# Moving the two row normalisations of the last attention group from GpSimd to ScalarE, with reciprocal roots left on GpSimd

A Trainium2 kernel in raw Bass, reviewed for correctness before it was run.

## The reference

~~~python
import numpy as np
import jax
import jax.numpy as jnp
def _softmax(x, axis=-1):
    return jax.nn.softmax(x, axis=axis)
def _gelu(x):
    return jax.nn.gelu(x, approximate=True)
def _silu(x):
    return jax.nn.silu(x)
def _sigmoid(x):
    return jax.nn.sigmoid(x)
def _layernorm(x, axis=-1, eps=1e-05):
    m = jnp.mean(x, axis=axis, keepdims=True)
    v = jnp.var(x, axis=axis, keepdims=True)
    return (x - m) / jnp.sqrt(v + eps)
def _scatter_add(tgt, idx, src, axis=0):
    return tgt.at[idx].add(src)
def _segment_sum(src, seg, n):
    return jax.ops.segment_sum(src, seg, n)
kernel_name = 'mk_sandwich_d1_jaxref_r8_ff4c01'
def setup_inputs(seed: int=0):
    np.random.seed(seed)
    _w = jnp.asarray
    def _L0_attn_setup():
        import jax, jax.numpy as jnp
        import numpy as np
        B, S, EMB = (2, 256, 512)
        NHEADS, KVHEADS, HEAD_D = (32, 8, 128)
        SPLITS = (NHEADS * HEAD_D, KVHEADS * HEAD_D, KVHEADS * HEAD_D)
        key = jax.random.key(seed)
        k1, k2, k3 = jax.random.split(key, 3)
        q = jax.random.normal(k1, (B, S, EMB), dtype=jnp.float32)
        w_qkv = jax.random.normal(k2, (sum(SPLITS), EMB), dtype=jnp.float32) * 0.02
        w_dense = jax.random.normal(k3, (EMB, NHEADS * HEAD_D), dtype=jnp.float32) * 0.02
        return {'q': q, 'w_qkv': w_qkv, 'w_dense': w_dense}
    _L0_attn_in = _L0_attn_setup()
    def _L0_ffn_setup():
        import jax, jax.numpy as jnp
        import numpy as np
        BS = 128
        FP8_MAX = 448.0
        def act_quant(x):
            T, K = x.shape
            xb = x.reshape(T, K // BS, BS)
            amax = jnp.max(jnp.abs(xb), axis=-1)
            scale = amax / FP8_MAX + 1e-12
            xq = (xb / scale[:, :, None]).reshape(T, K)
            return (xq, scale)
        def linear_dsv3(x, wq, w_scale):
            T, K = x.shape
            N = wq.shape[0]
            xq, xs = act_quant(x)
            xdq = (xq.reshape(T, K // BS, BS) * xs[:, :, None]).reshape(T, K)
            wdq = (wq.reshape(N // BS, BS, K // BS, BS) * w_scale[:, None, :, None]).reshape(N, K)
            return xdq @ wdq.T
        key = jax.random.key(seed)
        ks = jax.random.split(key, 4)
        DIM, INTER = (512, 1792)
        def make_qweight(k, n, m):
            w = jax.random.normal(k, (n, m), dtype=jnp.float32) * 0.02
            wb = w.reshape(n // BS, BS, m // BS, BS)
            amax = jnp.max(jnp.abs(wb), axis=(1, 3))
            scale = amax / FP8_MAX + 1e-12
            wq = (wb / scale[:, None, :, None]).reshape(n, m)
            return (wq, scale)
        x = jax.random.normal(ks[0], (2, 128, DIM), dtype=jnp.float32)
        w1, w1_scale = make_qweight(ks[1], INTER, DIM)
        w3, w3_scale = make_qweight(ks[2], INTER, DIM)
        w2, w2_scale = make_qweight(ks[3], DIM, INTER)
        return {'x': x, 'w1': w1, 'w1_scale': w1_scale, 'w3': w3, 'w3_scale': w3_scale, 'w2': w2, 'w2_scale': w2_scale}
    _L0_ffn_in = _L0_ffn_setup()
    _d = {'L0_attn_q': _L0_attn_in['q'], 'L0_attn_w_qkv': _L0_attn_in['w_qkv'], 'L0_attn_w_dense': _L0_attn_in['w_dense'], 'L0_ffn_w1': _L0_ffn_in['w1'], 'L0_ffn_w1_scale': _L0_ffn_in['w1_scale'], 'L0_ffn_w3': _L0_ffn_in['w3'], 'L0_ffn_w3_scale': _L0_ffn_in['w3_scale'], 'L0_ffn_w2': _L0_ffn_in['w2'], 'L0_ffn_w2_scale': _L0_ffn_in['w2_scale']}
    _x0 = _d['L0_attn_q']
    _d['L0_attn_q'] = jax.random.normal(jax.random.fold_in(jax.random.key(seed), 1), (1, 1024, 512), dtype=_x0.dtype)
    del _x0
    return _d
def reference(L0_attn_q, L0_attn_w_qkv, L0_attn_w_dense, L0_ffn_w1, L0_ffn_w1_scale, L0_ffn_w3, L0_ffn_w3_scale, L0_ffn_w2, L0_ffn_w2_scale):
    def _L0_attn_ref(q, w_qkv, w_dense):
        import jax, jax.numpy as jnp
        import numpy as np
        B, S, EMB = (2, 256, 512)
        NHEADS, KVHEADS, HEAD_D = (32, 8, 128)
        SPLITS = (NHEADS * HEAD_D, KVHEADS * HEAD_D, KVHEADS * HEAD_D)
        Bq, Sq, _ = q.shape
        qkv = q @ w_qkv.T
        qs, ks, vs = jnp.split(qkv, np.cumsum(SPLITS)[:-1], axis=-1)
        G = NHEADS // KVHEADS
        qh = qs.reshape(Bq, Sq, KVHEADS, G, HEAD_D)
        kh = ks.reshape(Bq, Sq, KVHEADS, HEAD_D)
        vh = vs.reshape(Bq, Sq, KVHEADS, HEAD_D)
        scale = 1.0 / jnp.sqrt(jnp.float32(HEAD_D))
        scores = jnp.einsum('bskgd,btkd->bkgst', qh, kh) * scale
        causal = jnp.tril(jnp.ones((Sq, Sq), dtype=bool))
        scores = jnp.where(causal, scores, jnp.finfo(scores.dtype).min)
        probs = jax.nn.softmax(scores, axis=-1)
        attn = jnp.einsum('bkgst,btkd->bskgd', probs, vh)
        attn = attn.reshape(Bq, Sq, NHEADS * HEAD_D)
        return attn @ w_dense.T
    def _L0_ffn_ref(x, w1, w1_scale, w3, w3_scale, w2, w2_scale):
        import jax, jax.numpy as jnp
        import numpy as np
        BS = 128
        FP8_MAX = 448.0
        def act_quant(x):
            T, K = x.shape
            xb = x.reshape(T, K // BS, BS)
            amax = jnp.max(jnp.abs(xb), axis=-1)
            scale = amax / FP8_MAX + 1e-12
            xq = (xb / scale[:, :, None]).reshape(T, K)
            return (xq, scale)
        def linear_dsv3(x, wq, w_scale):
            T, K = x.shape
            N = wq.shape[0]
            xq, xs = act_quant(x)
            xdq = (xq.reshape(T, K // BS, BS) * xs[:, :, None]).reshape(T, K)
            wdq = (wq.reshape(N // BS, BS, K // BS, BS) * w_scale[:, None, :, None]).reshape(N, K)
            return xdq @ wdq.T
        B, S, D = x.shape
        xf = x.reshape(-1, D)
        g = linear_dsv3(xf, w1, w1_scale)
        u = linear_dsv3(xf, w3, w3_scale)
        h = jax.nn.silu(g) * u
        y = linear_dsv3(h, w2, w2_scale)
        return y.reshape(B, S, D)
    x = L0_attn_q
    x = x + _layernorm(_L0_attn_ref(_layernorm(x, axis=-1), L0_attn_w_qkv, L0_attn_w_dense), axis=-1)
    x = x + _layernorm(_L0_ffn_ref(_layernorm(x, axis=-1), L0_ffn_w1, L0_ffn_w1_scale, L0_ffn_w3, L0_ffn_w3_scale, L0_ffn_w2, L0_ffn_w2_scale), axis=-1)
    return x
_drawn_inputs = setup_inputs
def setup_inputs(seed=0):
    import zlib
    import numpy as np
    out = dict(_drawn_inputs(seed))
    spreads = {}
    factors = {}
    for name, (base, spread) in spreads.items():
        noise = np.random.default_rng([zlib.crc32(name.encode()), seed]).standard_normal(out[name].shape)
        drawn = base * np.exp(spread * noise) if base else spread * noise
        out[name] = jnp.asarray(drawn.astype(out[name].dtype))
    for name, factor in factors.items():
        out[name] = (out[name] * factor).astype(out[name].dtype)
    return out
~~~

## The kernel before

This version passed the check below.

Parts that the change does not touch are left out, as marked.

~~~python
from contextlib import ExitStack
import concourse.bass as bass
from concourse import mybir
F32 = mybir.dt.float32
F32R = mybir.dt.float32r
ALU = mybir.AluOpType
ACT = mybir.ActivationFunctionType
AXX = mybir.AxisListType.X
P = 128
BANK = 512
NEG = -1.0e38
EPS = 1e-5
FP8_MAX = 448.0
SCALE_FLOOR = 1e-12
def sandwich_kernel(nc, x, w_attn, w_dense, w_up, w_down, s_up, s_down, out):
    S, D = x.shape
    G = w_attn.shape[0]
    KT = D // P
    WC = w_attn.shape[3]
    HG = WC // P - 2
    NT = S // P
    NH = S // BANK
    C = w_up.shape[0]
    CW = w_up.shape[3] // 2
    CB = CW // P
    SCALE = float(P) ** -0.5
    K_COL, V_COL = HG * P, (HG + 1) * P
    TPB = BANK // P
    assert D == BANK and HG == TPB and HG * P == D and C % 2 == 1 and 2 * CW == BANK and NH == 2
    ORDER = [t for a in range(NT // 2) for t in (a, NT - 1 - a)]
    def p_banks(s):
        return (ORDER[s] + TPB) // TPB
    def step_items(s, last):
        items, following, two = [], s < NT - 1, p_banks(s) == 2
        shares = [[], [0], [1], [2, 3]]
        for h in range(HG):
            items.append(("P", s, 0, h))
            if following:
                items.append(("S", s + 1, h))
            elif h == 0 and not last:
                items.append(("K", 0))
            if following and h >= 1:
                items.append(("E", s + 1, h - 1))
            if s >= 1:
                items += [("Y", s - 1, head) for head in shares[h]]
        if last and not following:
            items.append(("W", KT))
        if two:
            items.append(("P", s, 1, 0))
            if following:
                items.append(("E", s + 1, HG - 1))
            elif not last:
                items.append(("Q", 0, 0))
            items += [("P", s, 1, 1), ("PV", s, 0), ("P", s, 1, 2), ("PV", s, 1), ("P", s, 1, 3)]
        elif following:
            items.append(("E", s + 1, HG - 1))
        if s >= 1:
            items.append(("A", s - 1))
        if last:
            if 1 <= s <= KT:
                items.append(("W", s - 1))
            items += [(kind, s - lag) for kind, lag in (("stat_y", 1), ("residual", 2), ("scales", 3), ("norm_y", 1),
                                                        ("norm_x1", 2), ("quantise", 3)) if s >= lag]
        items += [("PV", s, j) for j in range(2 if two else 0, ORDER[s] + 1)]
        items.append(("O", s))
        if not last and 1 <= s <= KT:
            items.append(("W", s - 1))
        return items
    ENDING = [("K", 1), ("S", 0, 0), ("VT", 1), ("S", 0, 1), ("Q", 1, 0), ("V", 1), ("S", 0, 2), ("S", 0, 3),
              ("E", 0, 0), ("E", 0, 1), ("Q", 1, 1), ("E", 0, 2), ("E", 0, 3), ("Q", 1, 2), ("Q", 1, 3)]
    PROLOGUE = [*(("X", i) for i in range(TPB)), ("K", 0), ("X", 4), ("Q", 0, 0), ("X", 5), ("VT", 0), ("X", 6),
                ("Q", 0, 1), ("X", 7), ("V", 0), ("Q", 0, 2), ("Q", 0, 3)] + ENDING
    GROUP = ([item for s in range(NT) for item in step_items(s, False)]
             + [("VT", 0), *(("Y", NT - 1, h) for h in range(HG)), ("V", 0), ("D",), ("A", NT - 1), ("Q", 0, 1),
                ("Q", 0, 2), ("Q", 0, 3)] + ENDING)
    LAST_GROUP = [item for s in range(NT) for item in step_items(s, True)]
# ... lines 77 to 80 left out
    class Part:
        def __init__(self, items, g, uses, hi_copies):
            self.items, self.g, self.uses, self.hi_copies = items, g, uses, hi_copies
            self.first = items is PROLOGUE
            self.turn = {item: k for k, item in enumerate(turns(items))}
# ... lines 86 to 88 left out
        def use(self, item):
            return self.uses + self.turn[item]
        def hi(self, item):
            return self.hi_copies + self.copy[item] + 1
    T_PRO, T_GROUP = len(turns(PROLOGUE)), len(turns(GROUP))
    H_PRO, H_GROUP = len(copies(PROLOGUE)), len(copies(GROUP))
    T_LAST = T_PRO + (G - 1) * T_GROUP
    T_ATT = T_LAST + len(turns(LAST_GROUP))
    H_ATT = H_PRO + (G - 1) * H_GROUP + len(copies(LAST_GROUP))
    assert T_PRO % 2 == 0 and T_GROUP % 2 == 0 and T_ATT % 2 == 0
    def prologue():
        return Part(PROLOGUE, -1, 0, 0)
# ... lines 101 to 104 left out
    with ExitStack() as ctx:
        def sb(name, shape, dt=F32):
            return ctx.enter_context(nc.sbuf_tensor(name, shape, dt))
        def sem(name):
            return ctx.enter_context(nc.semaphore(name))
# ... lines 110 to 119 left out
        probs = sb("probs", [P, HG, S])
        vt = sb("vt", [P, BANK])
        xt = probs[:].rearrange("p h (u d) -> p (h u) d", d=D)
        y = sb("y", [P, NT, D])
        raw = sb("raw", [P, KT * WC])
        mask = sb("mask", [P, S])
        ident = sb("ident", [P, P])
        s_up_b = sb("s_up_b", [P, s_up.shape[1]])
        s_down_b = sb("s_down_b", [P, s_down.shape[1]])
        negmax = sb("negmax", [P, HG])
        lsum = sb("lsum", [P, HG])
        rsum = sb("rsum", [P, HG])
        st = sb("st", [P, NT, 6])
        mv = sb("mv", [P, NT, 2])
        mv1 = sb("mv1", [P, NT, 2])
        rstd = sb("rstd", [P, NT])
        rstd1 = sb("rstd1", [P, NT])
        half = sb("half", [P, 1])
        amax = sb("amax", [P, 2, KT])
        qs = sb("qs", [P, 2, KT])
        qr = sb("qr", [P, 2, KT])
        hmax = sb("hmax", [P, 2, CB])
        hs = sb("hs", [P, 2, CB])
        hr = sb("hr", [P, 2, CB])
        x1 = nc.alloc_sbuf_tensor_at("x1", [P, NT, D], F32, offset=xnT_lo_at)
        xn1T = [xnT_hi[:], pT[1][:].rearrange("p j c -> p (j c)").rearrange("p (k s) -> p k s", k=KT)]
        hT = [t[:].rearrange("p (s c) -> p s c", c=CW) for t in kT]
        g_sb = mask[:, 0:2 * CW].rearrange("p (s c) -> p s c", s=2)
        h_sb = mask[:, 2 * CW:4 * CW].rearrange("p (s c) -> p s c", s=2)
        raw_w = raw[:].rearrange("p (k c) -> p k c", k=KT)
        raw_wd = raw[:, 0:HG * D].rearrange("p (h d) -> p h d", h=HG)
        down_w = [t[:, :, 2 * CW:2 * CW + D] for t in qT]
        UPC = KT * 2 * CW
        raw_up = raw[:, 0:UPC].rearrange("p (k c) -> p k c", k=KT)
        raw_down = raw[:, UPC:UPC + CB * D].rearrange("p (k d) -> p k d", k=CB)
        psS = ctx.enter_context(nc.psum_tensor("psS", [P, 2, S], F32))
        psT = ctx.enter_context(nc.psum_tensor("psT", [P, 2, BANK], F32))
        psOY = ctx.enter_context(nc.psum_tensor("psOY", [P, 2, BANK], F32))
# ... lines 158 to 164 left out
        ffn_in = sem("ffn_in")
        out_done = sem("out_done")
        raw_free = sem("raw_free")
        const_ready = sem("const_ready")
        pool_passed = sem("pool_passed")
        dve_passed = sem("dve_passed")
        pool_step = sem("pool_step")
        w_ready = sem("w_ready")
        wd_ready = sem("wd_ready")
        stat_x, stat_y, stat_x1, stat_fin = (sem(f"stat_{n}") for n in ("x", "y", "x1", "fin"))
        rstd_x = sem("rstd_x")
        rstd_fin = sem("rstd_fin")
        root_step = sem("root_step")
        yn_ready = sem("yn_ready")
        x1n_ready = sem("x1n_ready")
        own_step = sem("own_step")
        xn_ready = sem("xn_ready")
        xn1_ready = sem("xn1_ready")
        t_full = sem("t_full")
        t_hi = sem("t_hi")
        t_done = sem("t_done")
        s_full = sem("s_full")
        s_done = sem("s_done")
        e_done = sem("e_done")
        r_done = sem("r_done")
# ... lines 190 to 212 left out
        def score_offset(i):
            return P if (i + 1) * P > BANK and (i + 1) * P % BANK == P else 0
        def softmax_count(part, s, h):
            return (part.g + (1 if s == 0 else 0)) * (NT * HG) + s * HG + h + 1
        def behind(item):
            back = {len(turns(p)) - 1 - turns(p).index(item) for p in (PROLOGUE, GROUP)}
# ... lines 219 to 222 left out
        def free_size(ap):
            return ap.shape[1] * (ap.shape[2] if len(ap.shape) == 3 else 1)
        def turned(item):
            kind, *a = item
# ... lines 227 to 234 left out
            s, b, h = a
            return [t[:, b * TPB:min((b + 1) * TPB, ORDER[s] + 1), h * P:(h + 1) * P] for t in pT]
        def split_passes(a, b):
            (a_hi, a_lo), (b_hi, b_lo) = a, b
            return [(a_hi, b_hi), (a_hi, b_lo), (a_lo, b_hi)]
        @block.sync
        def _(sp):
# ... lines 242 to 258 left out
            for i in ORDER:
                sp.dma_start(x1[:, i, :], x[i * P:(i + 1) * P, :]).then_inc(x_in[i], 16)
            with sp.Fori(1, C) as c:
                sp.wait_ge(raw_free, 2 * G + c)
                sp.dma_start(raw_up, w_up[c]).then_inc(ffn_in, 16)
                sp.dma_start(raw_down, w_down[c]).then_inc(ffn_in, 16)
            for s, i in enumerate(ORDER):
                sp.wait_ge(fin_ready, s + 1)
                sp.dma_start(out[i * P:(i + 1) * P, :], x1[:, i, :]).then_inc(out_done, 16)
            sp.wait_ge(out_done, 16 * NT)
        @block.gpsimd
        def _(pool):
            STEP_GROUP = HG + KT
            STEP_FFN = (G - 1) * STEP_GROUP + HG
            PIECES = KT + CB
            def inverse_root(rs, means, i, stat, done):
                pool.wait_ge(stat, i + 1)
                nc.gpsimd.tensor_tensor(rs[:, i:i + 1], means[:, i, 1:2], half[:], ALU.pow).then_inc(done, 1)
            def split(parts, source, step, done):
                wait_apart()
                nc.gpsimd.tensor_scalar(parts[0], source, 1.0, 1.0, ALU.mult, ALU.mult).then_inc(pool_step, 1)
                pool.wait_ge(pool_step, step)
                nc.gpsimd.tensor_tensor(parts[1], source, parts[0].bitcast(F32), ALU.subtract).then_inc(done, 1)
            def wait_apart():
                pool.sem_inc(pool_passed, 1)
            def norm_head(part, s, h):
# ... lines 285 to 287 left out
                nc.gpsimd.tensor_scalar(probs[:, h, 0:cols], probs[:, h, 0:cols], rsum[:, h:h + 1], 1.0,
                                        ALU.mult, ALU.mult).then_inc(p_ready, 1)
            def split_projections(g, k):
                if isinstance(g, int):
                    pool.wait_ge(w0_hi, k + 1)
                    nc.gpsimd.tensor_tensor(w[1][:, k, :], raw_w[:, k, :], w[0][:, k, :].bitcast(F32),
                                            ALU.subtract).then_inc(w_ready, 1)
                else:
                    split([t[:, k, :] for t in w], raw_w[:, k, :], (g - 1) * STEP_GROUP + HG + k + 1, w_ready)
# ... lines 297 to 305 left out
            def prepare(c, slot, k):
# ... lines 307 to 309 left out
                else:
                    source, parts = raw_down[:, k - KT, :], [t[:, slot * CB + k - KT, :] for t in down_w]
                    table, at, n, done = s_down_b, c * (CB * D // P) + (k - KT) * (D // P), D // P, down_ready
                blocks = source.rearrange("p (n c) -> p n c", c=P)
                scales = table[:, bass.ds(at, n)].unsqueeze(2).broadcast_to([P, n, P])
                step = STEP_FFN + c * (2 * PIECES) + 2 * k
                nc.gpsimd.tensor_tensor(blocks, blocks, scales, ALU.mult).then_inc(pool_step, 1)
                pool.wait_ge(pool_step, step + 1)
                split(parts, source, step + 2, done)
                if k == PIECES - 1:
                    pool.wait_ge(up_ready, c * KT + KT)
                    pool.wait_ge(down_ready, c * CB + CB)
                    pool.sem_inc(raw_free, 1)
            def quantise(tile, scale, inverse, done):
                wait_apart()
                for b in range(tile.shape[1] // P):
                    last = nc.gpsimd.tensor_scalar(tile[:, b * P:(b + 1) * P], tile[:, b * P:(b + 1) * P],
                                                   inverse[:, b:b + 1], scale[:, b:b + 1], ALU.mult, ALU.mult)
                last.then_inc(done, 1)
            def quantise_hidden(n, slot):
                pool.wait_ge(h_scaled, n + 1)
                quantise(h_sb[:, slot, :], hs[:, slot, :], hr[:, slot, :], h_ready)
            def feed_forward_chunk(c, slot, following):
                for i in range(NT):
# ... lines 334 to 344 left out
            def finish(s):
                if s < NT:
                    inverse_root(rstd, mv, s, stat_fin, rstd_fin)
                if s >= 1:
                    i = ORDER[s - 1]
                    pool.wait_ge(z_ready, s)
                    nc.gpsimd.tensor_tensor(x1[:, i, :], x1[:, i, :], y[:, i, :], ALU.add).then_inc(fin_ready, 1)
            nc.gpsimd.memset(half[:], -0.5).then_inc(const_ready, 1)
            nc.gpsimd.memset(ident[:], 0.0).then_inc(const_ready, 1)
            nc.gpsimd.memset(mask[:], 0.0).then_inc(const_ready, 1)
            pool.wait_ge(const_ready, 3)
            nc.gpsimd.affine_select(out=ident[:], in_=ident[:], compare_op=ALU.not_equal, fill=1.0, base=0,
                                    pattern=[[-1, P]], channel_multiplier=1).then_inc(const_ready, 1)
            nc.gpsimd.affine_select(out=mask[:, S - P:S], in_=mask[:, S - P:S], compare_op=ALU.is_ge, fill=NEG,
                                    base=0, pattern=[[-1, P]], channel_multiplier=1).then_inc(const_ready, 1)
            for i in range(NT):
                inverse_root(rstd, mv, i, stat_x, rstd_x)
                if 1 <= i <= KT:
                    split_projections(0, i - 1)
            nc.gpsimd.memset(y[:], 0.0).then_inc(const_ready, 1)
            split_dense(0)
            for h in range(HG):
                norm_head(prologue(), 0, h)
            with pool.Fori(0, G - 1) as g:
                part = group(g)
                for kind, *args in part.items:
                    if kind == "E":
                        norm_head(part, *args)
                    elif kind == "W":
                        if args == [0]:
                            pool.wait_ge(w_in, 16 * g + 16)
                            pool.wait_ge(t_full, part.uses)
                        split_projections(g + 1, *args)
                    elif kind == "D":
                        pool.wait_ge(y_full, g * NT + NT)
                        split_dense(g + 1)
            roots = [0]
            def norm(dst, src, means, rs, s, stat, done):
                inverse_root(rs, means, s, stat, root_step)
                roots[0] += 1
                pool.wait_ge(root_step, roots[0])
                nc.gpsimd.tensor_scalar(dst, src, means[:, s, 0:1], rs[:, s:s + 1], ALU.subtract,
                                        ALU.mult).then_inc(done, 1)
            def norm_y(s):
                norm(y[:, ORDER[s], :], y[:, ORDER[s], :], mv, rstd, s, stat_y, yn_ready)
            def norm_x1(s):
                norm(y[:, ORDER[s], :], x1[:, ORDER[s], :], mv1, rstd1, s, stat_x1, x1n_ready)
            def quantise_tile(s):
                pool.wait_ge(scaled, s + 1)
                quantise(y[:, ORDER[s], :], qs[:, s % 2, :], qr[:, s % 2, :], xn1_ready)
            part = last_group()
            for kind, *args in part.items:
                if kind == "E":
                    norm_head(part, *args)
                elif kind == "W":
                    if args == [0]:
                        pool.wait_ge(scales_in, 32)
                        pool.wait_ge(ffn_in, 32)
                        pool.wait_ge(t_full, T_LAST)
                    if args == [KT]:
                        pool.wait_ge(s_full, G * NT * HG)
                    prepare(0, 0, *args)
                elif kind == "norm_y":
                    norm_y(*args)
                elif kind == "norm_x1":
                    norm_x1(*args)
                elif kind == "quantise":
                    quantise_tile(*args)
            prepare(0, 0, KT + 1)
            norm_y(NT - 1)
            norm_x1(NT - 2)
            quantise_tile(NT - 3)
            for n in range(NT):
                quantise_hidden(n, n % 2)
                if n == 0:
                    norm_x1(NT - 1)
                    pool.wait_ge(ffn_in, 64)
                elif n <= 2:
                    quantise_tile(NT - 3 + n)
                if n < PIECES:
                    prepare(1, 1, n)
            with pool.Fori(0, (C - 3) // 2) as r:
                for e in range(2):
                    feed_forward_chunk(2 * r + 1 + e, (1 + e) % 2, True)
            feed_forward_chunk(C - 2, 1, True)
            feed_forward_chunk(C - 1, 0, False)
            for s in range(NT - 2, NT + 1):
                finish(s)
        @block.scalar
        def _(act):
            def hi_of_turn(dst, bank, count):
                act.wait_ge(t_full, count)
                src = psT[:, bank, 0:free_size(dst)]
                if len(dst.shape) == 3:
                    src = src.rearrange("p (a b) -> p a b", b=P)
                nc.scalar.copy(dst, src).then_inc(t_hi, 1)
            def exponentials(part, s, h):
                act.wait_ge(s_done, 2 + softmax_count(part, s, h))
                row = probs[:, h, 0:(ORDER[s] + 1) * P]
                nc.scalar.activation(row, row, ACT.Exp, bias=negmax[:, h:h + 1], scale=-1.0,
                                     accum_out=lsum[:, h:h + 1]).then_inc(e_done, 1)
            def attention(part):
                for item in part.items:
                    kind, *args = item
                    if item in part.copy:
                        hi_of_turn(turned(item)[0], part.bank(item), part.use(item) + 1)
                        if kind == "X" and args[0] < KT:
                            act.wait_ge(w0_in[args[0]], 16)
                            nc.scalar.copy(w[0][:, args[0], :], raw_w[:, args[0], :]).then_inc(w0_hi, 1)
                    elif kind == "E":
                        exponentials(part, *args)
                    elif kind == "O":
                        act.wait_ge(o_full, part.g * NT + args[0] + 1)
                        nc.scalar.copy(oT[0][:], psO).then_inc(o_hi, 1)
            def silu_gate(n, slot):
                act.wait_ge(gu_full, n + 1)
                nc.scalar.activation(g_sb[:, slot, :], psS[:, slot, 0:CW], ACT.Silu).then_inc(g_done, 1)
            def hi_of_hidden(n, slot):
                act.wait_ge(ht_full, n + 1)
                nc.scalar.copy(hT[0][:, slot, :], psS[:, slot, BANK:BANK + CW]).then_inc(ht_hi, 1)
            attention(prologue())
            with act.Fori(0, G - 1) as g:
                attention(group(g))
            attention(last_group())
            for n in range(NT + 1):
                if n >= 1:
                    silu_gate(n - 1, (n - 1) % 2)
                for i in ((0, 1) if n == 0 else (n + 1,)):
                    if i < NT:
                        hi_of_turn(tile_of(xn1T[0], ORDER[i]), i % 2, T_ATT + i + 1)
                if n >= 2:
                    hi_of_hidden(n - 2, n % 2)
            with act.Fori(0, (C - 1) // 2) as r:
                for m in range(2 * NT):
                    n = (2 * NT) * r + NT + m
                    silu_gate(n, m % 2)
                    hi_of_hidden(n - 1, (m - 1) % 2)
            hi_of_hidden(C * NT - 1, (C * NT - 1) % 2)
        @block.vector
        def _(dve):
            own = [0]
            def link(instruction):
                own[0] += 1
                instruction.then_inc(own_step, 1)
                dve.wait_ge(own_step, own[0])
            def lo_part(dst, psum, hi):
                return nc.vector.tensor_tensor(dst, psum, hi.bitcast(F32), ALU.subtract)
            def lo_of_turn(parts, bank, count):
                dve.wait_ge(t_hi, count)
                src = psT[:, bank, 0:free_size(parts[1])]
                if len(parts[1].shape) == 3:
                    src = src.rearrange("p (a b) -> p a b", b=P)
                lo_part(parts[1], src, parts[0]).then_inc(t_done, 1)
            def masked_max(part, s, h):
                dve.wait_ge(s_full, softmax_count(part, s, h))
                dve.sem_inc(dve_passed, 1)
                cols, at = (ORDER[s] + 1) * P, score_offset(ORDER[s])
                nc.vector.tensor_tensor_reduce(out=probs[:, h, 0:cols], in0=psS[:, h % 2, at:at + cols],
                                               in1=mask[:, S - cols:S], scale=-SCALE, scalar=-NEG,
                                               op0=ALU.add, op1=ALU.min,
                                               accum_out=negmax[:, h:h + 1]).then_inc(s_done, 1)
            def add_projection(part, s):
                dve.wait_ge(y_full, part.g * NT + s + 1)
                tile = y[:, ORDER[s], :]
                nc.vector.tensor_tensor(tile, psY, tile, ALU.add).then_inc(y_done, 1)
            def attention(part):
                for item in part.items:
# ... lines 512 to 518 left out
                    if kind == "VT":
                        dve.wait_ge(t_full, part.use(item) + 1)
                        nc.vector.tensor_copy(vt[:], psT[:, part.bank(item), :]).then_inc(t_done, 1)
                    elif item in part.copy:
                        lo_of_turn(turned(item), part.bank(item), part.hi(item))
                    elif kind == "S":
                        masked_max(part, *args)
                    elif kind == "E":
                        dve.wait_ge(e_done, softmax_count(part, *args))
                        h = args[1]
                        nc.vector.reciprocal(rsum[:, h:h + 1], lsum[:, h:h + 1]).then_inc(r_done, 1)
                    elif kind == "A":
                        add_projection(part, *args)
                    elif kind == "O":
                        dve.wait_ge(o_hi, part.g * NT + args[0] + 1)
                        lo_part(oT[1][:], psO, oT[0][:]).then_inc(o_done, 1)
                    elif kind == "stat_y":
                        output_statistics(*args)
                    elif kind == "residual":
                        residual(*args)
                    elif kind == "scales":
                        tile_scales(*args)
            def statistics(src, s, means, done):
                link(nc.vector.bn_stats(st[:, s, :], src))
                link(nc.vector.bn_aggr(means[:, s, :], st[:, s, :]))
                nc.vector.tensor_scalar(means[:, s, 1:2], means[:, s, 1:2], EPS, None, ALU.add).then_inc(done, 1)
            def normalise(dst, src, means, rs, s):
                return nc.vector.tensor_scalar(dst, src, means[:, s, 0:1], rs[:, s:s + 1], ALU.subtract, ALU.mult)
            def x_statistics(i):
                dve.wait_ge(x_in[i], 16)
                statistics(xt[:, i, :], i, mv, stat_x)
            def normalise_x(i):
                dve.wait_ge(rstd_x, i + 1)
                normalise(xt[:, i, :], xt[:, i, :], mv, rstd, i).then_inc(xn_ready, 1)
            def output_statistics(s):
                dve.wait_ge(y_done, (G - 1) * NT + s + 2)
                statistics(y[:, ORDER[s], :], s, mv, stat_y)
            def residual(s):
                i = ORDER[s]
                dve.wait_ge(x_in[i], 32)
                dve.wait_ge(yn_ready, s + 1)
                link(nc.vector.tensor_tensor(x1[:, i, :], x1[:, i, :], y[:, i, :], ALU.add))
                statistics(x1[:, i, :], s, mv1, stat_x1)
            def tile_scales(s):
                slot = s % 2
                dve.wait_ge(x1n_ready, s + 1)
                link(block_max(y[:, ORDER[s], :], amax[:, slot, :]))
                link(block_scale(qs[:, slot, :], amax[:, slot, :]))
                nc.vector.reciprocal(qr[:, slot, :], qs[:, slot, :]).then_inc(scaled, 1)
            def block_max(src, mx):
                return nc.vector.tensor_reduce(mx, src.rearrange("p (n c) -> p n c", c=P), AXX, ALU.max,
                                               apply_absolute_value=True)
            def block_scale(scale, mx):
                return nc.vector.tensor_scalar(scale, mx, 1.0 / FP8_MAX, SCALE_FLOOR, ALU.mult, ALU.add)
            def make_hidden(n, slot):
                dve.wait_ge(g_done, n + 1)
                nc.vector.tensor_tensor(h_sb[:, slot, :], psS[:, slot, CW:2 * CW], g_sb[:, slot, :],
                                        ALU.mult).then_inc(h_made, 1)
                dve.wait_ge(h_made, n + 1)
                block_max(h_sb[:, slot, :], hmax[:, slot, :]).then_inc(h_step, 1)
                dve.wait_ge(h_step, 2 * n + 1)
                block_scale(hs[:, slot, :], hmax[:, slot, :]).then_inc(h_step, 1)
                dve.wait_ge(h_step, 2 * n + 2)
                nc.vector.reciprocal(hr[:, slot, :], hs[:, slot, :]).then_inc(h_scaled, 1)
            def lo_of_hidden(n, slot):
                dve.wait_ge(ht_hi, n + 1)
                lo_part(hT[1][:, slot, :], psS[:, slot, BANK:BANK + CW], hT[0][:, slot, :]).then_inc(ht_done, 1)
            def add_down(n, s, first):
                dve.wait_ge(d_full, n + 1)
                tile, bank = y[:, ORDER[s], :], psOY[:, s % 2, :]
                if first:
                    nc.vector.tensor_copy(tile, bank).then_inc(d_done, 1)
                else:
                    nc.vector.tensor_tensor(tile, bank, tile, ALU.add).then_inc(d_done, 1)
            dve.sem_inc(s_done, 2)
            dve.sem_inc(o_done, 1)
            dve.sem_inc(y_done, 1)
            x_statistics(0)
            x_statistics(1)
            normalise_x(0)
            dve.wait_ge(const_ready, 5)
            attention(prologue())
            dve.wait_ge(const_ready, 6)
            with dve.Fori(0, G - 1) as g:
                attention(group(g))
            attention(last_group())
            for n in range(NT + 1):
                if n >= 1:
                    make_hidden(n - 1, (n - 1) % 2)
                for i in ((0, 1) if n == 0 else (n + 1,)):
                    if i < NT:
                        lo_of_turn([tile_of(t, ORDER[i]) for t in xn1T], i % 2, H_ATT + i + 1)
                    if NT - 2 <= i < NT:
                        link(nc.vector.memset(y[:, ORDER[i], :], 0.0))
                if n == 0:
                    add_projection(last_group(), NT - 1)
                    output_statistics(NT - 1)
                    residual(NT - 2)
                    tile_scales(NT - 3)
                elif n == 1:
                    residual(NT - 1)
                    tile_scales(NT - 2)
                elif n == 2:
                    tile_scales(NT - 1)
                if n >= 2:
                    lo_of_hidden(n - 2, n % 2)
                if n >= 3:
                    add_down(n - 3, n - 3, True)
            def feed_forward_step(n, m):
                make_hidden(n, m % 2)
                lo_of_hidden(n - 1, (m - 1) % 2)
                add_down(n - 2, (m - 2) % NT, False)
            def finish(s):
                if s < NT:
                    dve.wait_ge(d_done, (C - 1) * NT + s + 1)
                    statistics(y[:, ORDER[s], :], s, mv, stat_fin)
                if s >= 1:
                    tile = y[:, ORDER[s - 1], :]
                    dve.wait_ge(rstd_fin, s)
                    normalise(tile, tile, mv, rstd, s - 1).then_inc(z_ready, 1)
            with dve.Fori(0, (C - 3) // 2) as r:
                for m in range(2 * NT):
                    feed_forward_step((2 * NT) * r + NT + m, m)
# ... lines 642 to 651 left out
        def _(pe):
            def product(dst, pieces, **flags):
                terms = [t for lhs, rhs in pieces for t in split_passes(lhs, rhs)]
                for k, (a, b) in enumerate(terms):
                    last = nc.tensor.matmul(dst, a, b, start=(k == 0), stop=(k == len(terms) - 1))
                return last
            def turn_bank(part, item):
                if not part.first or part.turn[item] >= 2:
                    pe.wait_ge(t_done, part.use(item) - 1)
                return psT[:, part.bank(item), :]
            def project(part, item, col, half, first=False):
                bank = turn_bank(part, item)
                for m in range(KT):
# ... lines 665 to 668 left out
                    for k, (a, b) in enumerate(terms):
                        last = nc.tensor.matmul(bank, a, b, start=(m == 0 and k == 0), stop=(m == KT - 1 and k == 2))
                last.then_inc(t_full, 1)
            def turn_tile(bank, src, ready, count):
                pe.wait_ge(ready, count)
                for m in range(KT):
                    last = nc.tensor.transpose(bank[:, m * P:(m + 1) * P], src[:, m * P:(m + 1) * P], ident[:])
                last.then_inc(t_full, 1)
            def turn_values(part, item):
                bank = turn_bank(part, item)
                pe.wait_ge(t_done, part.use(("VT", item[1])) + 1)
                for m in range(TPB):
                    last = nc.tensor.transpose(bank[:, m * P:(m + 1) * P], vt[:, m * P:(m + 1) * P], ident[:])
                last.then_inc(t_full, 1)
            def scores(part, s, h):
                i = ORDER[s]
                if s == 0 and h == 0:
                    pe.wait_ge(t_done, part.use(("Q", 0, HG - 1)) + 1)
                if s == 1:
                    pe.wait_ge(t_done, part.uses - behind(("Q", 1, h)))
                pe.wait_ge(s_done, softmax_count(part, s, h))
                at, key = score_offset(i), 0
                while key < (i + 1) * P:
                    cols = max(2 * P, min(BANK - (at + key) % BANK, (i + 1) * P - key))
                    last = product(psS[:, h % 2, at + key:at + key + cols],
                                   [([t[:, h, i * P:(i + 1) * P] for t in qT], [t[:, key:key + cols] for t in kT])])
                    key += cols
                last.then_inc(s_full, 1)
            def turn_probs(part, item):
                _, s, b, h = item
# ... lines 699 to 701 left out
                for j in range(b * TPB, min((b + 1) * TPB, ORDER[s] + 1)):
                    last = nc.tensor.transpose(bank[:, (j % TPB) * P:(j % TPB + 1) * P],
                                               probs[:, h, j * P:(j + 1) * P], ident[:])
                last.then_inc(t_full, 1)
            def weighted_values(part, s, j):
                if j == 0:
# ... lines 708 to 712 left out
                if j == ORDER[s]:
                    last.then_inc(o_full, 1)
            def output_share(part, s, h):
                g = part.g
# ... lines 717 to 724 left out
                if h == HG - 1:
                    last.then_inc(y_full, 1)
            def attention(part):
                for item in part.items:
# ... lines 729 to 754 left out
            def turn_hidden(n, slot):
# ... lines 756 to 758 left out
                for m in range(CB):
                    last = nc.tensor.transpose(psS[:, slot, BANK + m * P:BANK + (m + 1) * P],
                                               h_sb[:, slot, m * P:(m + 1) * P], ident[:])
                last.then_inc(ht_full, 1)
            def down(n, slot, weights):
                pe.wait_ge(ht_done, n + 1)
# ... lines 765 to 810 left out
def kernel(L0_attn_q, L0_attn_w_qkv, L0_attn_w_dense, L0_ffn_w1, L0_ffn_w1_scale, L0_ffn_w3, L0_ffn_w3_scale,
# ... lines 812 to 816 left out
    S, D = x.shape
    KT, G, HG, C = D // P, 8, 4, 7
# ... lines 819 to 825 left out
    F = w1.shape[0]
    CW = F // C
    CB = CW // P
# ... lines 829 to 835 left out
    for name, a in (("x", x), ("w_attn", w_attn), ("w_dense", w_dense), ("w_up", w_up), ("w_down", w_down),
                    ("s_up", s_up), ("s_down", s_down)):
        arrays[f"in_{name}"] = np.ascontiguousarray(a)
        args.append(nc.dram_tensor(f"in_{name}", a.shape, F32, kind="ExternalInput").ap())
    args.append(nc.dram_tensor("result", (S, D), F32, kind="ExternalOutput").ap())
# ... lines 841 to 844 left out
~~~

## The change

The row normalisations after the last attention group (attention output, then residual) ran as full-width tensor_scalar instructions on GpSimd. The change keeps only the [P, 1] inverse roots there and gives ScalarE two passes per tile: an Identity activation with bias −mean, then a Copy with scale rstd. VectorE writes the negated mean beside the variance, and the passes are slotted between the heads of later attention steps and into the first feed-forward steps. The statistics scratch shrinks to two slots to make room, and an explicit wait now guards the two-slot quantisation scales.

~~~diff
--- before.py
+++ after.py
@@ -42,8 +42,10 @@
             if following and h >= 1:
                 items.append(("E", s + 1, h - 1))
             if s >= 1:
                 items += [("Y", s - 1, head) for head in shares[h]]
+            if last and s >= 2 + h // 2:
+                items.append((("center_y", "norm_y", "center_x1", "norm_x1")[h], s - 2 - h // 2))
         if last and not following:
             items.append(("W", KT))
         if two:
             items.append(("P", s, 1, 0))
@@ -58,10 +60,10 @@
             items.append(("A", s - 1))
         if last:
             if 1 <= s <= KT:
                 items.append(("W", s - 1))
-            items += [(kind, s - lag) for kind, lag in (("stat_y", 1), ("residual", 2), ("scales", 3), ("norm_y", 1),
-                                                        ("norm_x1", 2), ("quantise", 3)) if s >= lag]
+            items += [(kind, s - lag) for kind, lag in (("stat_y", 1), ("residual", 2), ("scales", 3), ("root_y", 1),
+                                                        ("root_x1", 2), ("quantise", 3)) if s >= lag]
         items += [("PV", s, j) for j in range(2 if two else 0, ORDER[s] + 1)]
         items.append(("O", s))
         if not last and 1 <= s <= KT:
             items.append(("W", s - 1))
@@ -128,13 +130,15 @@
         s_down_b = sb("s_down_b", [P, s_down.shape[1]])
         negmax = sb("negmax", [P, HG])
         lsum = sb("lsum", [P, HG])
         rsum = sb("rsum", [P, HG])
-        st = sb("st", [P, NT, 6])
+        st = sb("st", [P, 2, 6])
         mv = sb("mv", [P, NT, 2])
         mv1 = sb("mv1", [P, NT, 2])
         rstd = sb("rstd", [P, NT])
         rstd1 = sb("rstd1", [P, NT])
+        nmean = sb("nmean", [P, NT])
+        nmean1 = sb("nmean1", [P, NT])
         half = sb("half", [P, 1])
         amax = sb("amax", [P, 2, KT])
         qs = sb("qs", [P, 2, KT])
         qr = sb("qr", [P, 2, KT])
@@ -173,9 +177,10 @@
         wd_ready = sem("wd_ready")
         stat_x, stat_y, stat_x1, stat_fin = (sem(f"stat_{n}") for n in ("x", "y", "x1", "fin"))
         rstd_x = sem("rstd_x")
         rstd_fin = sem("rstd_fin")
-        root_step = sem("root_step")
+        rstd_y, rstd_x1 = sem("rstd_y"), sem("rstd_x1")
+        centered = sem("centered")
         yn_ready = sem("yn_ready")
         x1n_ready = sem("x1n_ready")
         own_step = sem("own_step")
         xn_ready = sem("xn_ready")
@@ -377,19 +382,12 @@
                         split_projections(g + 1, *args)
                     elif kind == "D":
                         pool.wait_ge(y_full, g * NT + NT)
                         split_dense(g + 1)
-            roots = [0]
-            def norm(dst, src, means, rs, s, stat, done):
-                inverse_root(rs, means, s, stat, root_step)
-                roots[0] += 1
-                pool.wait_ge(root_step, roots[0])
-                nc.gpsimd.tensor_scalar(dst, src, means[:, s, 0:1], rs[:, s:s + 1], ALU.subtract,
-                                        ALU.mult).then_inc(done, 1)
-            def norm_y(s):
-                norm(y[:, ORDER[s], :], y[:, ORDER[s], :], mv, rstd, s, stat_y, yn_ready)
-            def norm_x1(s):
-                norm(y[:, ORDER[s], :], x1[:, ORDER[s], :], mv1, rstd1, s, stat_x1, x1n_ready)
+            def root_y(s):
+                inverse_root(rstd, mv, s, stat_y, rstd_y)
+            def root_x1(s):
+                inverse_root(rstd1, mv1, s, stat_x1, rstd_x1)
             def quantise_tile(s):
                 pool.wait_ge(scaled, s + 1)
                 quantise(y[:, ORDER[s], :], qs[:, s % 2, :], qr[:, s % 2, :], xn1_ready)
             part = last_group()
@@ -403,24 +401,23 @@
                         pool.wait_ge(t_full, T_LAST)
                     if args == [KT]:
                         pool.wait_ge(s_full, G * NT * HG)
                     prepare(0, 0, *args)
-                elif kind == "norm_y":
-                    norm_y(*args)
-                elif kind == "norm_x1":
-                    norm_x1(*args)
+                elif kind == "root_y":
+                    root_y(*args)
+                elif kind == "root_x1":
+                    root_x1(*args)
                 elif kind == "quantise":
                     quantise_tile(*args)
+            root_y(NT - 1)
+            root_x1(NT - 2)
             prepare(0, 0, KT + 1)
-            norm_y(NT - 1)
-            norm_x1(NT - 2)
-            quantise_tile(NT - 3)
             for n in range(NT):
                 quantise_hidden(n, n % 2)
                 if n == 0:
-                    norm_x1(NT - 1)
+                    root_x1(NT - 1)
                     pool.wait_ge(ffn_in, 64)
-                elif n <= 2:
+                if n < 3:
                     quantise_tile(NT - 3 + n)
                 if n < PIECES:
                     prepare(1, 1, n)
             with pool.Fori(0, (C - 3) // 2) as r:
@@ -442,11 +439,29 @@
                 act.wait_ge(s_done, 2 + softmax_count(part, s, h))
                 row = probs[:, h, 0:(ORDER[s] + 1) * P]
                 nc.scalar.activation(row, row, ACT.Exp, bias=negmax[:, h:h + 1], scale=-1.0,
                                      accum_out=lsum[:, h:h + 1]).then_inc(e_done, 1)
+            def center(dst, src, negmean, s, stat):
+                act.wait_ge(stat, s + 1)
+                nc.scalar.activation(dst, src, ACT.Identity, bias=negmean[:, s:s + 1]).then_inc(centered, 1)
+            def norm(dst, rs, s, root, uses, done):
+                act.wait_ge(centered, uses)
+                act.wait_ge(root, s + 1)
+                nc.scalar.activation(dst, dst, ACT.Copy, scale=rs[:, s:s + 1]).then_inc(done, 1)
+            def norms(kind, s):
+                tile = y[:, ORDER[s], :]
+                if kind == "center_y":
+                    center(tile, tile, nmean, s, stat_y)
+                elif kind == "norm_y":
+                    norm(tile, rstd, s, rstd_y, max(2 * s, 1), yn_ready)
+                elif kind == "center_x1":
+                    center(tile, x1[:, ORDER[s], :], nmean1, s, stat_x1)
+                elif kind == "norm_x1":
+                    norm(tile, rstd1, s, rstd_x1, min(2 * s + 3, 2 * NT), x1n_ready)
             def attention(part):
                 for item in part.items:
                     kind, *args = item
+                    norms(*item[:2]) if kind in ("center_y", "norm_y", "center_x1", "norm_x1") else None
                     if item in part.copy:
                         hi_of_turn(turned(item)[0], part.bank(item), part.use(item) + 1)
                         if kind == "X" and args[0] < KT:
                             act.wait_ge(w0_in[args[0]], 16)
@@ -471,8 +486,13 @@
                     silu_gate(n - 1, (n - 1) % 2)
                 for i in ((0, 1) if n == 0 else (n + 1,)):
                     if i < NT:
                         hi_of_turn(tile_of(xn1T[0], ORDER[i]), i % 2, T_ATT + i + 1)
+                if n < 3:
+                    for kind, s in ((("center_y", NT - 2), ("norm_y", NT - 2), ("center_x1", NT - 3), ("norm_x1", NT - 3)),
+                                    (("center_y", NT - 1), ("norm_y", NT - 1), ("center_x1", NT - 2), ("norm_x1", NT - 2)),
+                                    (("center_x1", NT - 1), ("norm_x1", NT - 1)))[n]:
+                        norms(kind, s)
                 if n >= 2:
                     hi_of_hidden(n - 2, n % 2)
             with act.Fori(0, (C - 1) // 2) as r:
                 for m in range(2 * NT):
@@ -537,11 +557,13 @@
                     elif kind == "residual":
                         residual(*args)
                     elif kind == "scales":
                         tile_scales(*args)
-            def statistics(src, s, means, done):
-                link(nc.vector.bn_stats(st[:, s, :], src))
-                link(nc.vector.bn_aggr(means[:, s, :], st[:, s, :]))
+            def statistics(src, s, means, done, negmean=None):
+                link(nc.vector.bn_stats(st[:, s % 2, :], src))
+                link(nc.vector.bn_aggr(means[:, s, :], st[:, s % 2, :]))
+                if negmean is not None:
+                    nc.vector.tensor_scalar(negmean[:, s:s + 1], means[:, s, 0:1], -1.0, None, ALU.mult)
                 nc.vector.tensor_scalar(means[:, s, 1:2], means[:, s, 1:2], EPS, None, ALU.add).then_inc(done, 1)
             def normalise(dst, src, means, rs, s):
                 return nc.vector.tensor_scalar(dst, src, means[:, s, 0:1], rs[:, s:s + 1], ALU.subtract, ALU.mult)
             def x_statistics(i):
@@ -551,18 +573,20 @@
                 dve.wait_ge(rstd_x, i + 1)
                 normalise(xt[:, i, :], xt[:, i, :], mv, rstd, i).then_inc(xn_ready, 1)
             def output_statistics(s):
                 dve.wait_ge(y_done, (G - 1) * NT + s + 2)
-                statistics(y[:, ORDER[s], :], s, mv, stat_y)
+                statistics(y[:, ORDER[s], :], s, mv, stat_y, nmean)
             def residual(s):
                 i = ORDER[s]
                 dve.wait_ge(x_in[i], 32)
                 dve.wait_ge(yn_ready, s + 1)
                 link(nc.vector.tensor_tensor(x1[:, i, :], x1[:, i, :], y[:, i, :], ALU.add))
-                statistics(x1[:, i, :], s, mv1, stat_x1)
+                statistics(x1[:, i, :], s, mv1, stat_x1, nmean1)
             def tile_scales(s):
                 slot = s % 2
                 dve.wait_ge(x1n_ready, s + 1)
+                if s >= 2:
+                    dve.wait_ge(xn1_ready, s - 1)
                 link(block_max(y[:, ORDER[s], :], amax[:, slot, :]))
                 link(block_scale(qs[:, slot, :], amax[:, slot, :]))
                 nc.vector.reciprocal(qr[:, slot, :], qs[:, slot, :]).then_inc(scaled, 1)
             def block_max(src, mx):
@@ -613,14 +637,12 @@
                 if n == 0:
                     add_projection(last_group(), NT - 1)
                     output_statistics(NT - 1)
                     residual(NT - 2)
-                    tile_scales(NT - 3)
-                elif n == 1:
+                if n == 1:
                     residual(NT - 1)
-                    tile_scales(NT - 2)
-                elif n == 2:
-                    tile_scales(NT - 1)
+                if n < 3:
+                    tile_scales(NT - 3 + n)
                 if n >= 2:
                     lo_of_hidden(n - 2, n % 2)
                 if n >= 3:
                     add_down(n - 3, n - 3, True)
~~~

## The check

The check is the build for the chip, then a run in the instruction-level simulator with its race detector on. The run must end, and the outputs must be finite and agree with the reference within bounds. The ways it can end:

A. it passes
B. a data race: two accesses to the same memory (SBUF, PSUM or DRAM) that nothing orders, a PSUM bank conflict among them
C. a semaphore race: a wait that different increments can meet, or an increment or clear that is not ordered with a wait and can change what the wait sees
D. deadlock or hang: instructions wait on each other for ever, whether the build finds the cycle, the simulator stops, or the run times out
E. NaN or inf turns up in an output or on the way
F. wrong values: finite, but they differ from the reference by more than the check allows
G. a read of memory that was never written or still holds another tile's data, or an access out of bounds
H. the build refuses the kernel: no space, an operand or instruction that the hardware rules do not allow, or a check of the builder such as low-precision accumulation
I. the chip stops the program with an error

## The review, before the run

The numbers are NT=8, G=8, HG=KT=4, and ORDER=[0,7,1,6,2,5,3,4].

**`centered` counts.** ScalarE alone increments and waits on it.
- Step 2 runs center_y(0), giving 1; norm_y(0) waits max(0,1)=1.
- Step 3 runs center_y(1), giving 2, wait 2; then center_x1(0), giving 3, wait 2·0+3=3.
- Each later step adds two. Step 7 reaches 10 with center_y(5) and 11 with center_x1(4).
- The tail gives 12/13 at n=0, 14/15 at n=1 and 16 at n=2. The waits are 12, 13, 14, 15 and min(17,16)=16.

Each wait equals the count left by the centring just before it. Every tile 0..7 gets each of the four passes once.

**Deadlock inside the last group.** Each wait points to an item earlier in the shared list.
- center_y(s-2) and norm_y(s-2) in step s need stat_y and root_y from step s-1.
- residual(s-2) follows norm_y(s-2) in the same step.
- center_x1(s-3) and norm_x1(s-3) need residual and root_x1 from step s-1.
- scales(s-3) follows norm_x1(s-3), and quantise(s-3) follows scales.

**Deadlock in the tail.**
- GpSimd's root_y(7) and root_x1(6) need VectorE's n=0 work. That work needs norm_y(6), which has root_y(6) from step 7.
- ScalarE at n=1 needs rstd_y ≥ 8 and rstd_x1 ≥ 7. Both are issued before `quantise_hidden(0)`.
- root_x1(7) waits on residual(7) at VectorE n=1, after make_hidden(0). That in turn lets `quantise_hidden(0)` go first.
- tile_scales(7) needs xn1_ready ≥ 6, from quantise_tile(5) at GpSimd n=0.
- The `ffn_in` 64 wait needs raw_free from prepare(0,0,5), which still precedes the loop.
- Tiles 5, 6 and 7 are quantised at n=0..2, ahead of their transposes.

**Scale slots.** The old GpSimd order kept tile_scales(s) behind quantise(s-2). That order is gone. `dve.wait_ge(xn1_ready, s - 1)` replaces it, and increment s-1 is exactly quantise(s-2).

**The y tile.** add_projection, statistics, centre, norm, residual, centre, norm, block_max and quantise form a chain. Its links are y_done, stat_y, centered, yn_ready, stat_x1, centered, x1n_ready and scaled. The centring of x1 overwrites y only after residual has read it: stat_x1 follows a linked add.

**Reuse of rstd and mv.** The final statistics rewrite mv[:, s]. GpSimd's earlier read is ordered through rstd_y, norm_y and yn_ready to VectorE. The final root rewrites rstd after stat_fin, which lies behind ScalarE's read by the same chain. rstd1, mv1, nmean and nmean1 are not reused.

**st with two slots.** Only VectorE touches it. bn_stats and bn_aggr are both linked, so slot s%2 is drained before the next write.

**Space and semaphores.** st drops from 192 to 48 bytes per partition, and the two mean arrays add 64. Semaphores grow by two.

**Numerics.** (x + (−mean))·rstd rounds as the old subtract-then-multiply did. The Trainium skill's "ScalarE: Activation LUTs" page says the scale and bias affine may take [128,1] pointer operands. It also lists identity in the 1-ULP budget and copy and identity as present in every table set.

**Least trusted place.** The negated-mean write, `nc.vector.tensor_scalar(negmean[:, s:s + 1], ...)`, has no increment of its own. ScalarE reads it after `stat`, which the next VectorE instruction raises. VectorE is strict FIFO, so that completion covers the earlier write. GpSimd's quantise loop in the passing version already relies on `last.then_inc` the same way. The two VectorE instructions touch disjoint bytes, and bn_aggr is linked before them. The second doubt is whether the builder accepts a Copy with a pointer scale; an affine operand there looks legal.

The item filters for turns and copies are not shown. The old list already carried lowercase kinds such as norm_y, so the new ones should pass through as well.

Chances: A 86%, B 5%, C 1%, D 3%, E 0.5%, F 1.5%, G 0.5%, H 2%, I 0.5%.

Forecast: A

## The result

The version passed the check.

## An earlier try

An earlier version of this change failed with a data race:

~~~text
RaceCondition: Single-core race (core 0)
READ(qr) without proper synchronization with prior op WRITE(qr) which is DVE instruction #1540, but this READ is only synchronized with DVE instructions through #1529.
Prior Instruction I-3251 : DVE Reciprocal wait:S[own_step]>=72 out=[dt.float32@qr_set+4:[[8, 128], [1, 4]]] in=[dt.float32@qs_set+4:[[8, 128], [1, 4]]]  update:S[scaled]++1
Current Instruction I-660 :  PL TensorScalarPtr out=[dt.float32@y_set+2560:[[4096, 128], [1, 128]]] in=[dt.float32@y_set+2560:[[4096, 128], [1, 128]], dt.float32@qr_set+4:[[8, 128], [1, 1]], dt.float32@qs_set+4:[[8, 128], [1, 1]]] op0=AluOpType.mult reverse0=False op1=AluOpType.mult reverse1=False apply_transpose=False is_tensor_scalar_addr=False is_scalar_tensor_tensor=False is_tensor_tensor_scan=False negate_second_output=False 
  Fi
~~~

From that version to this one:

~~~diff
--- before.py
+++ after.py
@@ -578,18 +578,20 @@
             def residual(s):
                 i = ORDER[s]
                 dve.wait_ge(x_in[i], 32)
                 dve.wait_ge(yn_ready, s + 1)
                 link(nc.vector.tensor_tensor(x1[:, i, :], x1[:, i, :], y[:, i, :], ALU.add))
                 statistics(x1[:, i, :], s, mv1, stat_x1, nmean1)
             def tile_scales(s):
                 slot = s % 2
                 dve.wait_ge(x1n_ready, s + 1)
+                if s >= 2:
+                    dve.wait_ge(xn1_ready, s - 1)
                 link(block_max(y[:, ORDER[s], :], amax[:, slot, :]))
                 link(block_scale(qs[:, slot, :], amax[:, slot, :]))
                 nc.vector.reciprocal(qr[:, slot, :], qs[:, slot, :]).then_inc(scaled, 1)
             def block_max(src, mx):
                 return nc.vector.tensor_reduce(mx, src.rearrange("p (n c) -> p n c", c=P), AXX, ALU.max,
                                                apply_absolute_value=True)
             def block_scale(scale, mx):
                 return nc.vector.tensor_scalar(scale, mx, 1.0 / FP8_MAX, SCALE_FLOOR, ALU.mult, ALU.add)
             def make_hidden(n, slot):
~~~

## Why

The earlier try differs from this version by one guarded wait (two lines), so it shows what fails without that wait.

**The scale slots, as the failed run shows them.** `qs` and `qr` have two slots, and `slot = s % 2`. The report's read starts at `y_set+2560`, which is 5 × 512, so it is tile 5. In ORDER = [0,7,1,6,2,5,3,4] that is s = 5, slot 1, block 0.

The report's write is a Reciprocal with `wait:S[own_step]>=72`. The link count identifies it.
- The eight x statistics give 16.
- The last group adds 14 (stat_y 0..6), 18 (residual 0..5) and 10 (scales 0..4), which reaches 58.
- At n = 0, output_statistics(7), residual(6) and tile_scales(5) reach 65.
- At n = 1, residual(7) and tile_scales(6) reach 70.
- At n = 2, tile_scales(7) reaches 72.

So tile_scales(7) overwrote slot 1 while nothing ordered it against quantise_tile(5).

The sync point fits as well. In GpSimd's n = 0 trip, `root_x1(NT - 1)` stands before `quantise_tile(NT - 3 + n)`, so the quantise has seen VectorE through residual(7). If waits are not numbered, exactly eleven VectorE instructions follow: three of tile_scales(6), four of make_hidden(1), one lo_of_turn and three of tile_scales(7). That is 1529 to 1540.

**Why the order had been lost.** tile_scales(7) waits `x1n_ready` ≥ 8. Before the change GpSimd raised that in norm_x1(7), after quantise_tile(5). Now ScalarE raises it once root_x1(7) is done, and that root precedes the quantise.

For s = 2..6, root_x1(s) still follows quantise(s − 2) in GpSimd's code, so only s = 7 was exposed. The failed run fits this: the part of its report that is printed names no earlier pair.

**Why it holds now.** `dve.wait_ge(xn1_ready, s - 1)` asks at s = 7 for the sixth increment, which is quantise_tile(5). A target of s − 2 would ask only for quantise_tile(4) and leave the pair open (not run).

The wait makes no cycle. Ahead of quantise_tile(5), GpSimd needs make_hidden(0), residual(7) and the second pair of weight loads. The VectorE work stands at n = 1, before tile_scales(7) at n = 2.

**`centered`.** The waits equal the running count: 1, then 2 and 3, and so on to 14, 15 and 16. Without `min(2 * s + 3, 2 * NT)` the last wait would be 17 against 16 increments, a hang (not run). Without `max(2 * s, 1)` norm_y(0) would not wait for its own centring (not run).

**Root placement.** `root_y(NT - 1)` and `root_x1(NT - 2)` stand before the n loop, so ScalarE's scale passes at n = 1 can start. VectorE's residual(7) then releases root_x1(7).

**`st` and `nmean`.** bn_stats and bn_aggr are linked, so a slot of `st` is read before VectorE rewrites it. The write of the negated mean is issued before the instruction that raises `stat`. The detector accepted that in-order signal.

The passing run does not say how large the numerical error was, nor whether other tail orders would hold. Putting quantise_tile(5) back before root_x1(7) might also have ordered the slots (not run).

## On a chip

The pass leaves open whether ScalarE always sees `negmean`, since its write carries no increment and the next VectorE instruction signals for it; the Trainium skill's "VectorE: DVE Perf Modes" page warns that the drain between VectorE instructions is not a data-visibility fence, but measures only same-engine reads. Nothing shown measures this cross-engine case. The accuracy of the Identity and Copy passes on silicon rests on the activation-table pages, not on a chip run of this kernel.

## The review in hindsight

The forecast of A was right. The step that decided it is "`dve.wait_ge(xn1_ready, s - 1)` replaces it, and increment s-1 is exactly quantise(s-2)". It found the slot reuse that the earlier try failed on, and matched the wait to the right increment. The tail check that quantise_tile(5) runs at GpSimd n = 0 showed the new wait could be met.

One statement is too broad. "That order is gone" holds only for s = 7. For s = 2..6, root_x1(s) still follows quantise(s − 2) in GpSimd's code, and ScalarE raises `x1n_ready` only after that root. Setting the position of each root against each quantise would have shown that the tail alone needed the wait.

The place named as least trusted, the unsignalled `negmean` write, passed the detector. The `qs`/`qr` reuse, which had failed without its wait, was closed by the wait that the review had checked.

## What to carry to other kernels

When work moves from one engine to another, list the orderings that the old engine's program order gave for free, above all for small two-slot side buffers such as scales. For each slot, find the wait that holds the writer of use s until the reader of use s − 2 is done, and check it in the prologue and tail as well as in the steady steps. Here, by the code, the steady steps kept the order by a roundabout path and the reordered tail lost it; the race report names a pair from that tail. A wait on the reader's own completion semaphore can hold the writer; check which increment its count asks for, that this increment covers every read of the slot, and that nothing the reader waits for comes after the new wait in the writer's code.
